# A change to a kernel

A Trainium2 kernel in Tile for eight cores. Each change is traced through the code before it is run; then its result is given, and at the end why.

## The inputs

From the reference program:

~~~python
kernel_name = 'mk_prb_d1_jaxref_r4_e89807'
_drawn_inputs = setup_float32
def setup_float32(seed: int=0):
    np.random.seed(seed)
    _w = jnp.asarray
    def _L0_attn_setup():
        import jax, jax.numpy as jnp
        import numpy as np
        B, T, D, H, R = (1, 1024, 256, 16, 64)
        HD = D // H
        STD = 0.02
        def _low_rank_proj(x, a, b):
            mid = jnp.einsum('btd,hdr->bhtr', x, a)
            return jnp.einsum('bhtr,hrd->bhtd', mid, b)
        key = jax.random.key(0)
        ks = jax.random.split(key, 8)
        return {'hidden_states': jax.random.normal(ks[0], (B, T, D), jnp.float32), 'q_a': STD * jax.random.normal(ks[1], (H, D, R), jnp.float32), 'q_b': STD * jax.random.normal(ks[2], (H, R, HD), jnp.float32), 'k_a': STD * jax.random.normal(ks[3], (H, D, R), jnp.float32), 'k_b': STD * jax.random.normal(ks[4], (H, R, HD), jnp.float32), 'v_w': STD * jax.random.normal(ks[5], (D, D), jnp.float32), 'v_b': jnp.zeros((D,), jnp.float32), 'o_w': STD * jax.random.normal(ks[6], (D, D), jnp.float32), 'o_b': jnp.zeros((D,), jnp.float32)}
    _L0_attn_in = _L0_attn_setup()
    def _L0_ffn_setup():
        import jax, jax.numpy as jnp
        import numpy as np
        N_EXPERT_CAPACITY = 2
        key = jax.random.key(0)
        k1, k2, k3, k4 = jax.random.split(key, 4)
        B, S, D, E, F = (8, 256, 256, 8, 512)
        x = jax.random.normal(k1, (B, S, D), dtype=jnp.float32)
        choice_w = jax.random.uniform(k2, (E, D), dtype=jnp.float32, minval=-1.0, maxval=1.0) * (1.0 / np.sqrt(D))
        w1 = jax.random.uniform(k3, (E, D, F), dtype=jnp.float32, minval=-1.0, maxval=1.0) * (1.0 / np.sqrt(D))
        w2 = jax.random.uniform(k4, (E, F, D), dtype=jnp.float32, minval=-1.0, maxval=1.0) * (1.0 / np.sqrt(F))
        return {'x': x, 'choice_w': choice_w, 'w1': w1, 'w2': w2}
    _L0_ffn_in = _L0_ffn_setup()
    _d = {'L0_attn_hidden_states': _L0_attn_in['hidden_states'], 'L0_attn_q_a': _L0_attn_in['q_a'], 'L0_attn_q_b': _L0_attn_in['q_b'], 'L0_attn_k_a': _L0_attn_in['k_a'], 'L0_attn_k_b': _L0_attn_in['k_b'], 'L0_attn_v_w': _L0_attn_in['v_w'], 'L0_attn_v_b': _L0_attn_in['v_b'], 'L0_attn_o_w': _L0_attn_in['o_w'], 'L0_attn_o_b': _L0_attn_in['o_b'], 'L0_ffn_choice_w': _L0_ffn_in['choice_w'], 'L0_ffn_w1': _L0_ffn_in['w1'], 'L0_ffn_w2': _L0_ffn_in['w2']}
    _x0 = _d['L0_attn_hidden_states']
    _d['L0_attn_hidden_states'] = jax.random.normal(jax.random.fold_in(jax.random.key(0), 1), (16, 512, 256), dtype=_x0.dtype)
    del _x0
    return _d
def setup_float32(seed=0):
    import zlib
    import numpy as np
    out = dict(_drawn_inputs(seed))
    spreads = {'L0_attn_v_b': (0.0, 0.292), 'L0_attn_o_b': (0.0, 0.1)}
    factors = {'L0_attn_q_a': 8.0,
     'L0_attn_q_b': 8.0,
     'L0_attn_k_a': 8.0,
     'L0_attn_k_b': 8.0,
     'L0_attn_v_w': 4.8}
    for name, (base, spread) in spreads.items():
        noise = np.random.default_rng([zlib.crc32(name.encode()), seed]).standard_normal(out[name].shape)
        drawn = base * np.exp(spread * noise) if base else spread * noise
        out[name] = jnp.asarray(drawn.astype(out[name].dtype))
    for name, factor in factors.items():
        out[name] = (out[name] * factor).astype(out[name].dtype)
    return out
def setup_inputs():
    return {k: jnp.asarray(v).astype(jnp.bfloat16) for k, v in setup_float32(0).items()}
~~~

## The kernel

This version passes the check below.

~~~python
from concourse.libnrt import PhysicalAddress
from concourse.replica_groups import get_dma_mask_from_physical, logical_to_physical_core_id
from itertools import chain
import concourse.bass as bass
import concourse.tile as tile
from concourse import mybir
from concourse.masks import make_identity
F32 = mybir.dt.float32
BF = mybir.dt.bfloat16
I32 = mybir.dt.int32
U16 = mybir.dt.uint16
ACT = mybir.ActivationFunctionType
ALU = mybir.AluOpType
AX = mybir.AxisListType
CORES = ("core_a", "core_b", "hbm")
SHIFT = 26.0
def input_shard_spec():
    return {"L0_attn_hidden_states": (CORES, None, None)}
def kernel(tc, ins, outs):
    nc = tc.nc
    V, A, G, PE, SY = nc.vector, nc.scalar, nc.gpsimd, nc.tensor, nc.sync
    x = ins["L0_attn_hidden_states"]
    out = outs[0]
    NB = 2
    with (
        tc.sbuf_pool(name="cst", bufs=1) as cst,
        tc.sbuf_pool(name="wrk", bufs=2) as wrk,
        tc.sbuf_pool(name="ptp", bufs=12) as ptp,
        tc.psum_pool(name="psc", bufs=2) as psc,
        tc.psum_pool(name="psm", bufs=2) as psm,
        tc.psum_pool(name="psy", bufs=1) as psy,
        tc.tile_pool(name="drm", bufs=1, space=bass.MemoryType.DRAM) as drm,
    ):
        def sb(shape, dt, name):
            return cst.tile(shape, dt, name=name)
        early_cm = tc.sbuf_pool(name="early", bufs=1)
        early = early_cm.__enter__()
        def eb(shape, dt, name):
            return early.tile(shape, dt, name=name)
        def mps(shape, dt, name="mps"):
            return psm.tile(shape, dt, name=name, tag="mps")
        epst = sb([128, 1], F32, "epst")
        V.memset(epst[:], 1e-5)
        warm = sb([128, 1], F32, "warm")
        A.activation(warm[:], epst[:], ACT.Sqrt)
        x_sb = sb([128, 8, 256], BF, "x_sb")
        aT = {(nm, g): eb([128, 1, 1024], BF, f"aT{nm}{g}") for nm in "kq" for g in range(2)}
        def load_aT(nm, g):
            src = ins[f"L0_attn_{nm}_a"][:, :, :].flatten().rearrange("(m c) -> m c", c=128)
            SY.dma_start_transpose(out=aT[nm, g][:], in_=src[1024 * g : 1024 * g + 1024, :])
        qb = eb([128, 16, 2, 16], BF, "qb")
        kb = eb([128, 16, 2, 16], BF, "kb")
        G.memset(kb[:], 0.0)
        G.memset(qb[:], 0.0)
        vw = eb([128, 2, 256], BF, "vw")
        owT = sb([128, 2, 256], BF, "owT")
        cw = eb([8, 256], BF, "cw")
        vb = sb([128, 2], BF, "vb")
        ob = sb([128, 256], BF, "ob")
        w1 = sb([128, 8, 2, 512], BF, "w1")
        w2 = sb([128, 8, 4, 256], BF, "w2")
        xv = x[:, :, :].rearrange("b (t p) d -> p (b t) d", p=128)
        SY.dma_start(out=x_sb[:, 0:4], in_=xv[:, 0:4])
        for nm, t_ in (("k", kb), ("q", qb)):
            src = ins[f"L0_attn_{nm}_b"][:, :, :].rearrange("h r e -> r h e")
            for hh in range(2):
                A.dma_start(out=t_[64 * hh : 64 * hh + 64, :, hh], in_=src)
            load_aT(nm, 0)
        SY.dma_start(out=x_sb[:, 4:8], in_=xv[:, 4:8])
        A.dma_start(out=cw[:], in_=ins["L0_ffn_choice_w"][:, :])
        SY.dma_start(out=vw[:], in_=ins["L0_attn_v_w"][:, :].rearrange("(a p) i -> p a i", p=128))
        xT = eb([128, 2, 1024], BF, "xT")
        for b in range(NB):
            SY.dma_start_transpose(out=xT[:, :, 512 * b : 512 * b + 512], in_=x[b])
        load_aT("k", 1)
        load_aT("q", 1)
        SY.dma_start_transpose(out=owT[:], in_=ins["L0_attn_o_w"][:, :])
        with nc.allow_non_contiguous_dma(reason="512-byte bias vector"):
            A.dma_start(out=vb[:], in_=ins["L0_attn_v_b"][:].rearrange("(a p) -> p a", p=128))
        SY.dma_start(out=ob[:], in_=ins["L0_attn_o_b"][:].partition_broadcast(128))
        for e in range(8):
            SY.dma_start(out=w1[:, e], in_=ins["L0_ffn_w1"][e].rearrange("(p h) f -> p h f", h=2))
        SY.dma_start(out=w2[:, 0:4], in_=ins["L0_ffn_w2"][0:4].rearrange("e (a p) d -> p e a d", p=128))
        SY.dma_start(out=w2[:, 4:8], in_=ins["L0_ffn_w2"][4:8].rearrange("e (a p) d -> p e a d", p=128))
        ip_i = sb([128, 1], I32, "ip_i")
        G.iota(ip_i[:], pattern=[[0, 1]], base=0, channel_multiplier=1)
        f_i = eb([128, 32], I32, "f_i")
        G.iota(f_i[:], pattern=[[1, 32]], base=0, channel_multiplier=0)
        wz = eb([128, 512], BF, "wz")
        V.memset(wz[:], 0.0)
        ident = sb([128, 128], BF, "ident")
        make_identity(nc, ident[:])
        tmp_i = sb([128, 1], I32, "tmp_i")
        maskO = sb([128, 1], F32, "maskO")
        maskE = sb([128, 1], F32, "maskE")
        tmp_i3 = sb([128, 1], I32, "tmp_i3")
        head4 = sb([128, 1], F32, "head4")
        mask4 = sb([128, 4], F32, "mask4")
        shb = sb([128, 1], F32, "shb")
        G.memset(shb[:], -SHIFT)
        vpad = sb([128, NB * 4, 16, 32], BF, "vpad")
        identf = sb([128, 128], F32, "identf")
        make_identity(nc, identf[:])
        ones = sb([128, 128], BF, "ones")
        G.memset(ones[:], 1.0)
        se_i = eb([128, 8], I32, "se_i")
        G.iota(se_i[:], pattern=[[-16, 8]], base=0, channel_multiplier=1)
        sel = sb([128, 2, 8], BF, "sel")
        G.memset(sel[:], 0.0)
        iota_p = sb([128, 1], F32, "iota_p")
        tmp_i2 = sb([128, 1], I32, "tmp_i2")
        c1 = sb([128, 1], F32, "c1")
        same8 = eb([128, 32], F32, "same8")
        bd_i = eb([128, 128], I32, "bd_i")
        G.iota(bd_i[:], pattern=[[1, 128]], base=128, channel_multiplier=-1)
        rep16 = sb([128, 128], BF, "rep16")
        cc_i = eb([128, 8], I32, "cc_i")
        G.iota(cc_i[:], pattern=[[1, 8]], base=0, channel_multiplier=0)
        s4 = eb([128, 2], I32, "s4")
        s4f = eb([128, 2], F32, "s4f")
        maskc = sb([128, 8], F32, "maskc")
        gt = sb([128, 8, 8, 2], BF, "gt")
        tk_i = eb([128, 4], I32, "tk_i")
        G.iota(tk_i[:], pattern=[[128, 4]], base=-256, channel_multiplier=1)
        q8 = eb([128, 1], I32, "q8")
        q8f = eb([128, 1], F32, "q8f")
        st = sb([128, 8, 6], F32, "st")
        mv = sb([128, 8, 2], F32, "mv")
        rstd = sb([128, 8], F32, "rstd")
        xn = sb([128, 8, 256], BF, "xn")
        va = sb([128, 8], F32, "va")
        si = sb([128, 8], I32, "si")
        sq = sb([128, 8], F32, "sq")
        def stats(i):
            V.bn_stats(st[:, i], x_sb[:, i])
            V.bn_aggr(mv[:, i], st[:, i])
        def newton(b):
            bs = slice(4 * b, 4 * b + 4)
            V.tensor_scalar(va[:, bs], mv[:, bs, 1], 1e-5, None, ALU.add)
            yield
            V.tensor_scalar(si[:, bs], va[:, bs].bitcast(I32), 1, None, ALU.logical_shift_right)
            yield
            V.tensor_scalar(rstd[:, bs].bitcast(I32), si[:, bs], -1.0, float(0x5F3759DF), ALU.mult, ALU.add)
            yield
            for _ in range(3):
                V.tensor_tensor(sq[:, bs], rstd[:, bs], rstd[:, bs], ALU.mult)
                yield
                V.scalar_tensor_tensor(sq[:, bs], sq[:, bs], -0.5, va[:, bs], ALU.mult, ALU.mult)
                yield
                V.scalar_tensor_tensor(rstd[:, bs], sq[:, bs], 1.5, rstd[:, bs], ALU.add, ALU.mult)
                yield
        def dsl(ap2, H):
            return ap2.rearrange("p (m h) -> p h m", h=2)[:, H]
        xnT = sb([128, 2, 1024], BF, "xnT")
        def xpose(src, dst, b, e0, e1):
            tp = mps([128, 2, 512], BF)
            for i in range(4):
                for H in range(2):
                    PE.transpose(tp[:, H, 128 * i : 128 * i + 128], dsl(src[:, b * 4 + i], H), ident[:])
            sl = slice(512 * b, 512 * b + 512)
            if e0 is e1 is A:
                A.copy(dst[:, :, sl], tp[:])
            else:
                for H, e in enumerate((e0, e1)):
                    if e is A:
                        A.copy(dst[:, H, sl], tp[:, H])
                    else:
                        V.tensor_copy(dst[:, H, sl], tp[:, H])
        WT = {}
        def w_fold(nm, g, tag, eng):
            b_ = kb if nm == "k" else qb
            wp = psy.tile([128, 8, 2, 16], F32, name="wp", tag=tag) if tag else mps([128, 8, 2, 16], F32)
            for h in range(8):
                PE.matmul(
                    wp[:, h],
                    lhsT=aT[nm, g][:, 0, 128 * h : 128 * h + 128],
                    rhs=b_[:, 8 * g + h],
                    start=True, stop=True,
                )
            w_ = sb([128, 2, 8, 16], BF, f"W{nm}{g}")
            src = wp[:].rearrange("p h a e -> p a h e")
            if eng is A:
                A.copy(w_[:], src)
            else:
                V.tensor_copy(w_[:], src)
            for H in range(2):
                WT[nm, g, H] = w_[:, H].rearrange("p h e -> p (h e)")
        qT = sb([128, 2, 1024], BF, "qT")
        kM = sb([128, 4, 2, 1024], BF, "kM")
        MORD = (0, 2, 1, 3)
        def proj_qk(b, g, qeng=None):
            for nm in ("k", "q"):
                pp = mps([128, 512], F32)
                for H in range(2):
                    PE.matmul(pp[:], lhsT=WT[nm, g, H], rhs=xnT[:, H, 512 * b : 512 * b + 512], start=(H == 0), stop=(H == 1))
                sl = slice(512 * b, 512 * b + 512)
                if nm == "q":
                    if qeng is A:
                        A.copy(qT[:, g, sl], pp[:])
                    else:
                        V.tensor_copy(qT[:, g, sl], pp[:])
                else:
                    kt = wrk.tile([128, 512], BF, name="kt")
                    A.copy(kt[:], pp[:])
                    for m in MORD:
                        V.tensor_scalar(kM[:, m, g, sl], kt[:], mask4[:, m : m + 1], None, ALU.mult)
        vT = sb([128, 2, 256], BF, "vT")
        def lps(shape, dt):
            return psy.tile(shape, dt, name="lps", tag="L")
        cwT = sb([128, 2, 8], BF, "cwT")
        sew = sb([128, 8], F32, "sew")
        order = tc.manual_schedule(
            engines={mybir.EngineType.PE, mybir.EngineType.Activation, mybir.EngineType.DVE, mybir.EngineType.Pool}
        )
        order.__enter__()
        V.tensor_scalar(tmp_i[:], ip_i[:], 16, None, ALU.bitwise_and)
        V.tensor_scalar(tmp_i3[:], ip_i[:], 4, 3, ALU.logical_shift_right, ALU.bitwise_and)
        V.tensor_scalar(tmp_i2[:], ip_i[:], 7, None, ALU.bitwise_and)
        V.tensor_scalar(q8[:], ip_i[:], 31, 3, ALU.bitwise_and, ALU.logical_shift_right)
        V.tensor_scalar(f_i[:], f_i[:], 3, None, ALU.logical_shift_right)
        V.tensor_scalar(maskO[:], tmp_i[:], 16.0, None, ALU.is_equal)
        V.tensor_scalar(maskE[:], tmp_i[:], 0.0, None, ALU.is_equal)
        V.tensor_copy(head4[:], tmp_i3[:])
        V.tensor_scalar(c1[:], tmp_i2[:], 1.0, None, ALU.add)
        V.tensor_copy(q8f[:], q8[:])
        for m in range(4):
            V.tensor_scalar(mask4[:, m : m + 1], head4[:], float(m), None, ALU.is_equal)
        V.tensor_scalar(same8[:], f_i[:], q8f[:], None, ALU.is_equal)
        dm = psc.tile([128, 2, 512], F32, name="dm", tag="sc")
        def warmup(n):
            for i in range(n):
                PE.matmul(dm[:, i % 2], lhsT=wz[:, 0:128], rhs=wz[:], start=True, stop=True, skip_group_check=True)
        warmup(10)
        for i in range(4):
            stats(i)
        A.activation(sq[:, 0:4], mv[:, 0:4, 1], ACT.Sqrt, bias=epst[:])
        V.reciprocal(rstd[:, 0:4], sq[:, 0:4])
        A.activation(warm[:], shb[:], ACT.Exp)
        w_fold("k", 0, "Y", A)
        for i in range(4):
            V.tensor_scalar(xn[:, i], x_sb[:, i], mv[:, i, 0:1], rstd[:, i : i + 1], ALU.subtract, ALU.mult)
        warmup(6)
        w_fold("q", 0, "L", A)
        xpose(xn, xnT, 0, A, V)
        proj_qk(0, 0, A)
        row_i = eb([128, 128, 8], I32, "row_i")
        G.iota(row_i[:], pattern=[[1, 128], [0, 8]], base=1, channel_multiplier=0)
        vp2 = vpad[:].rearrange("p t (h par) w -> p (t h) (par w)", par=2)
        G.memset(vp2[:, :, 16:48], 1.0)
        iotaE = sb([128, 128, 8], BF, "iotaE")
        G.tensor_copy(iotaE[:], row_i[:])
        rl = sb([128, 4, 32], F32, "rl")
        yT = sb([128, 2, NB, 512], BF, "yT")
        pts = {}
        Ls = {}
        us = {}
        late_cm = tc.sbuf_pool(name="late", bufs=1, reuse_waits="tile")
        def lb(shape, dt, name):
            return late.tile(shape, dt, name=name)
        units = [(b, g, qd, kind) for g in range(2) for b in range(NB) for kind in range(5) for qd in range(2)]
        def score(i):
            b, g, qd, kind = units[i]
            u = psc.tile([128, 2, 512], F32, name="u", tag="sc")
            pt = ptp.tile([128, 2, 512], BF, name="pt")
            us[i] = u, pt
            if kind < 2:
                items = [(0, kind, 0)]
            elif kind < 4:
                items = [(0, kind - 2, 1), (384, kind - 2, 3)]
            else:
                items = [(0, 0, 2), (256, 1, 2)]
            for c0, par, j in items:
                n = 512 - 128 * j
                for bank in range(2):
                    r = qd + 2 * bank
                    rows = slice(64 * bank, 64 * bank + 64)
                    PE.matmul(
                        u[:, bank, c0 : c0 + n],
                        lhsT=kM[rows, 2 * qd + par, g, 512 * b + 128 * j : 512 * b + 128 * j + 128],
                        rhs=qT[rows, g, 512 * b + 128 * j : 512 * b + 512],
                        start=True, stop=True, skip_group_check=True,
                    )
                    pts[b, g, r, par, j] = (pt, bank, c0)
        def expo(i):
            u, pt = us.pop(i)
            kind = units[i][3]
            A.activation(pt[:], u[:], ACT.Exp, bias=shb[:], scale=0.25)
            if kind < 2:
                aps = [(pt[:, :, 0:128], [[0, 2], [1, 128]])]
            elif kind < 4:
                aps = [(pt[:, :, 0:128], [[0, 2], [1, 128]]), (pt[:, :, 384:512], [[0, 2], [1, 128]])]
            else:
                blk = pt[:].rearrange("p a (c t) -> p a c t", c=2)[:, :, :, 0:128]
                aps = [(blk, [[0, 2], [0, 2], [1, 128]])]
            for blk, pat in aps:
                G.affine_select(out=blk, in_=blk, pattern=pat, compare_op=ALU.is_ge, fill=0.0, base=0, channel_multiplier=-1)
        def av(b, g):
            Y = {}
            for jps in (((0, 0),), ((0, 1),), ((1, 0), (3, 0)), ((1, 1), (3, 1)), ((2, 0), (2, 1))):
                for j, par in jps:
                    if j == 0:
                        Y[par] = psy.tile([128, 512], F32, name="Y", tag="YL"[par])
                    for r in range(4):
                        pt, bank, c0 = pts[b, g, r, par, j]
                        n = 512 - 128 * j
                        PE.matmul(
                            Y[par][32 * r : 32 * r + 32, 128 * j : 512],
                            lhsT=vpad[:, b * 4 + j, g * 8 + 2 * r + par],
                            rhs=pt[:, bank, c0 : c0 + n],
                            start=(j == 0), stop=(j == 2), skip_group_check=True,
                        )
                yield
            Ya = [wrk.tile([128, 512], BF, name=f"Ya{par}") for par in range(2)]
            A.copy(Ya[0][:], Y[0][:])
            V.tensor_copy(Ya[1][:], Y[1][:])
            yield
            ltp = mps([128, 4, 8], F32)
            for t in range(4):
                for par in range(2):
                    PE.matmul(ltp[:, t], lhsT=Ya[par][:, 128 * t : 128 * t + 128], rhs=sel[:, par], start=(par == 0), stop=(par == 1))
            rr = rl[:, 2 * b + g]
            V.reciprocal(rr, ltp[:].rearrange("p t c -> p (t c)"))
            rlb = wrk.tile([128, 4, 8, 16], BF, name="rlb")
            V.tensor_copy(rlb[:].rearrange("p t c e -> p (t c) e"), rr[:, :, None].to_broadcast([128, 32, 16]))
            yu = wrk.tile([128, 512], BF, name="yu")
            V.tensor_scalar(yu[:], Ya[1][:], maskO[:], None, ALU.mult)
            V.scalar_tensor_tensor(yu[:], Ya[0][:], maskE[:], yu[:], ALU.mult, ALU.add)
            yield
            R = mps([128, 512], F32)
            for t in range(4):
                PE.matmul(R[:, 128 * t : 128 * t + 128], lhsT=rlb[:, t].rearrange("p c e -> p (c e)"), rhs=ident[:], start=True, stop=True)
            V.tensor_tensor(yT[:, g, b], yu[:], R[:], ALU.mult)
            yield
        def g_vT():
            tpv = mps([128, 4, 128], BF)
            for H in range(2):
                for a in range(2):
                    PE.transpose(tpv[:, H * 2 + a], dsl(vw[:, a], H), ident[:])
            yield
            V.tensor_copy(vT[:].rearrange("p h (a o) -> p (h a) o", a=2), tpv[:])
        def g_w(nm):
            w_fold(nm, 1, None, V)
            yield
        def g_proj_v(b):
            for s2 in range(2):
                pp = mps([128, 2, 256], F32)
                for s in range(2):
                    t = b * 4 + s2 * 2 + s
                    for H in range(2):
                        PE.matmul(pp[:, s], lhsT=xnT[:, H, 128 * t : 128 * t + 128], rhs=vT[:, H], start=(H == 0), stop=(H == 1))
                t0 = b * 4 + s2 * 2
                src = pp[:].rearrange("p s (hp par e) -> p (s hp) par e", par=2, e=16)
                dst = vpad[:, t0 : t0 + 2].rearrange("p s (hp par) w -> p (s hp) (par w)", par=2)
                for par in range(2):
                    V.tensor_copy(dst[:, :, par * 48 : par * 48 + 16], src[:, :, par])
                yield
        def g_proj_qk(b, g):
            sl = slice(512 * b, 512 * b + 512)
            for nm in ("k", "q"):
                with tc.high_priority():
                    pp = mps([128, 512], F32)
                    for H in range(2):
                        PE.matmul(pp[:], lhsT=WT[nm, g, H], rhs=xnT[:, H, sl], start=(H == 0), stop=(H == 1))
                yield
                with tc.high_priority():
                    if nm == "q":
                        V.tensor_copy(qT[:, g, sl], pp[:])
                    else:
                        kt = wrk.tile([128, 512], BF, name="kt")
                        A.copy(kt[:], pp[:])
                        for m in MORD:
                            V.tensor_scalar(kM[:, m, g, sl], kt[:], mask4[:, m : m + 1], None, ALU.mult)
        def g_xnT1():
            tp = mps([128, 2, 512], BF)
            for i in range(4):
                for H in range(2):
                    PE.transpose(tp[:, H, 128 * i : 128 * i + 128], dsl(xn[:, 4 + i], H), ident[:])
            yield
            V.tensor_copy(xnT[:, :, 512:1024], tp[:])
        lg = eb([128, 8, 8], F32, "lg")
        t1 = eb([128, 8, 8], F32, "t1")
        m8 = sb([128, 8], F32, "m8")
        s8 = sb([128, 8], F32, "s8")
        prob = eb([128, 8, 8], F32, "prob")
        prep = eb([128, 4, 16, 8], F32, "prep")
        VV = eb([128, 512], F32, "VV")
        lo = sb([128, 1], F32, "lo")
        thr = sb([128, 1], F32, "thr")
        base = sb([128, 1], F32, "base")
        cnt = sb([128, 1], F32, "cnt")
        cnt32 = eb([128, 32], F32, "cnt32")
        junk32 = eb([128, 32], F32, "junk32")
        npz = sb([128, 1], F32, "npz")
        junk = eb([128, 512], BF, "junk")
        msk = eb([128, 512], F32, "msk")
        cum = eb([128, 512], F32, "cum")
        zer = eb([128, 512], BF, "zer")
        pos = eb([128, 512], BF, "pos")
        posT = sb([128, 4, 16], BF, "posT")
        posd = drm.tile([128, 512], BF, name="posd")
        def g_router():
            for i in range(4, 8):
                stats(i)
            tpc = lps([128, 2, 8], BF)
            for c in range(2):
                PE.transpose(tpc[:, c], cw[:, 128 * c : 128 * c + 128], ident[0:8, 0:8])
            V.tensor_copy(cwT[:], tpc[:])
            yield
            rp = lps([128, 9, 8], F32)
            for c in range(2):
                PE.matmul(rp[:, 8], lhsT=ones[:], rhs=cwT[:, c], start=(c == 0), stop=(c == 1))
            for i in range(4):
                for c in range(2):
                    PE.matmul(rp[:, i], lhsT=xT[:, c, 128 * i : 128 * i + 128], rhs=cwT[:, c], start=(c == 0), stop=(c == 1))
            n1 = newton(1)
            for _ in range(6):
                next(n1)
            yield
            for i in range(4, 8):
                for c in range(2):
                    PE.matmul(rp[:, i], lhsT=xT[:, c, 128 * i : 128 * i + 128], rhs=cwT[:, c], start=(c == 0), stop=(c == 1))
            next(n1)
            V.tensor_copy(sew[:], rp[:, 8])
            next(n1)
            V.tensor_tensor(t1[:], mv[:, :, 0:1].to_broadcast([128, 8, 8]), sew[:, None, :].to_broadcast([128, 8, 8]), ALU.mult)
            next(n1)
            V.tensor_tensor(lg[:], rp[:, 0:8], t1[:], ALU.subtract)
            for _ in n1:
                pass
            V.tensor_tensor(lg[:], lg[:], rstd[:, :, None].to_broadcast([128, 8, 8]), ALU.mult)
            for i in range(4, 6):
                V.tensor_scalar(xn[:, i], x_sb[:, i], mv[:, i, 0:1], rstd[:, i : i + 1], ALU.subtract, ALU.mult)
            V.tensor_reduce(m8[:], lg[:], AX.X, ALU.max)
            for i in range(6, 8):
                V.tensor_scalar(xn[:, i], x_sb[:, i], mv[:, i, 0:1], rstd[:, i : i + 1], ALU.subtract, ALU.mult)
            V.tensor_tensor(lg[:], lg[:], m8[:, :, None].to_broadcast([128, 8, 8]), ALU.subtract)
            yield
            A.activation(lg[:], lg[:], ACT.Exp)
            yield
            V.tensor_reduce(s8[:], lg[:], AX.X, ALU.add)
            V.reciprocal(s8[:], s8[:])
            V.tensor_tensor(prob[:], lg[:], s8[:, :, None].to_broadcast([128, 8, 8]), ALU.mult)
            pv = prob[:].rearrange("p (b t) e -> p t b e", b=2)
            for t in range(4):
                V.tensor_copy(prep[:, t].rearrange("p (b e) k -> p b e k", b=2), pv[:, t][:, :, :, None].to_broadcast([128, 2, 8, 8]))
            V.tensor_copy(gt[:, :, :, 0], prob[:])
            yield
            vps = lps([128, 512], F32)
            for t in range(4):
                PE.transpose(vps[:, 128 * t : 128 * t + 128], prep[:, t].rearrange("p r k -> p (r k)"), identf[:])
            V.tensor_copy(VV[:], vps[:])
            w = 1.0 / 9.0
            V.memset(lo[:], 0.0)
            V.tensor_scalar(thr[:], c1[:], w, lo[:], ALU.mult, ALU.add)
            yield
            NIT = 8
            for it in range(NIT):
                V.tensor_scalar(junk[:], VV[:], thr[:], None, ALU.is_ge, ALU.add, accum_out=cnt[:])
                yield
                V.transpose(cnt32[:], cnt[:].to_broadcast([128, 32]))
                V.scalar_tensor_tensor(junk32[:], cnt32[:], 127.5, same8[:], ALU.is_ge, ALU.mult, accum_out=npz[:])
                if it < NIT - 1:
                    V.tensor_scalar(base[:], c1[:], w / 9.0, lo[:], ALU.mult, ALU.add)
                    V.scalar_tensor_tensor(thr[:], npz[:], w, base[:], ALU.mult, ALU.add)
                V.scalar_tensor_tensor(lo[:], npz[:], w, lo[:], ALU.mult, ALU.add)
                w = w / 9.0
                yield
            V.tensor_scalar(msk[:], VV[:], lo[:], None, ALU.is_ge)
            V.tensor_tensor_scan(cum[:], msk[:], zer[:], 0.0, ALU.add, ALU.add)
            V.tensor_tensor(pos[:], cum[:], msk[:], ALU.mult)
            SY.dma_start(out=posd[:], in_=pos[:])
            yield
            ptps = mps([128, 4, 128], BF)
            for t in range(4):
                PE.transpose(ptps[:, t], pos[:, 128 * t : 128 * t + 128], ident[:])
            V.tensor_copy(posT[:], ptps[:].rearrange("p t (r k) -> p t r k", k=8)[:, :, :, 0])
            yield
        gsb = sb([128, 16], F32, "gsb")
        hTs = {}
        ohT = sb([128, 16, 512], BF, "ohT")
        def g_dispatch(b):
            oh = wrk.tile([128, 4, 128, 8], BF, name="oh", bufs=1)
            for t in range(4):
                V.tensor_tensor(oh[:, t], iotaE[:], posT[:, t, None, b * 8 : b * 8 + 8].to_broadcast([128, 128, 8]), ALU.is_equal)
                if t % 2:
                    yield
            gp = mps([128, 8, 2], F32)
            for e in range(8):
                for t in range(4):
                    PE.matmul(gp[:, e], lhsT=oh[:, t, :, e], rhs=gt[:, b * 4 + t, e], start=(t == 0), stop=(t == 3))
                if e == 3:
                    yield
            V.tensor_copy(gsb[:, b * 8 : b * 8 + 8], gp[:, :, 0])
            tc8 = wrk.tile([128, 8, 8], BF, name="tc8")
            V.tensor_tensor(tc8[:], gp[:, :, 1:2].to_broadcast([128, 8, 8]), maskc[:, None, :].to_broadcast([128, 8, 8]), ALU.mult)
            yield
            ip = mps([128, 64], F32)
            PE.matmul(ip[:], lhsT=rep16[:], rhs=tc8[:].rearrange("p e c -> p (e c)"), start=True, stop=True)
            idx = wrk.tile([128, 64], U16, name="idx")
            V.tensor_scalar(idx[:], ip[:], 256.0, 2.0, ALU.add, ALU.mult)
            yield
            for q in range(2):
                G.indirect_copy(
                    xin[:, b, 4 * q : 4 * q + 4].rearrange("p e s h -> p (e s) h"),
                    xnI[:, b],
                    idx[:, 32 * q : 32 * q + 32],
                    True,
                )
            yield
        def g_h(e):
            hT = late.tile([128, 4, 256], BF, name=f"hT{e}")
            hp = psc.tile([128, 4, 256], F32, name="hp", tag="sc")
            for f in range(4):
                for H in range(2):
                    PE.matmul(hp[:, f], lhsT=w1[:, e, H, 128 * f : 128 * f + 128], rhs=xin[:, :, e, :, H], start=(H == 0), stop=(H == 1))
            yield
            A.activation(hT[:], hp[:], ACT.Silu)
            hTs[e] = hT
        bias = sb([128, 256], F32, "bias")
        xb = sb([128, 8, 256], F32, "xb")
        def g_bias():
            vbb = wrk.tile([128, 2, 128], BF, name="vbb", bufs=1)
            V.tensor_copy(vbb[:], vb[:, :, None].to_broadcast([128, 2, 128]))
            yield
            bps = mps([128, 256], F32)
            for gi in range(2):
                PE.matmul(bps[:], lhsT=vbb[:, gi], rhs=owT[:, gi], start=(gi == 0), stop=(gi == 1))
            V.tensor_tensor(bias[:], bps[:], ob[:], ALU.add)
            yield
        def g_ohT():
            def bc(c):
                t_ = wrk.tile([128, 4, 512], BF, name="posbc")
                SY.dma_start(out=t_[:], in_=posd[:].rearrange("(r k) t -> r k t", k=8)[4 * c : 4 * c + 4, 0].partition_broadcast(128))
                return t_
            nxt = [bc(0), bc(1)]
            yield
            for c in range(4):
                cur = nxt.pop(0)
                for i in range(4):
                    V.tensor_scalar(ohT[:, 4 * c + i], cur[:, i], iota_p[:], None, ALU.is_equal)
                    if i == 1:
                        yield
                if c < 2:
                    nxt.append(bc(c + 2))
                yield
        def g_const():
            V.tensor_scalar(iota_p[:], ip_i[:], 1.0, None, ALU.add)
            for par in range(2):
                V.tensor_scalar(sel[:, par, par::2], se_i[:, par::2], 16.0 - 32.0 * par, None, ALU.is_equal)
            V.tensor_scalar(bd_i[:], bd_i[:], 15, None, ALU.bitwise_and)
            V.tensor_scalar(rep16[:], bd_i[:], 0.0, None, ALU.is_equal)
            yield
            V.tensor_scalar(s4[:, 0:1], ip_i[:], 4, None, ALU.logical_shift_right)
            V.tensor_copy(s4f[:, 0:1], s4[:, 0:1])
            V.tensor_scalar(maskc[:], cc_i[:], s4f[:, 0:1], None, ALU.is_equal)
            V.tensor_copy(gt[:, :, :, 1].rearrange("p (b t) e -> p b t e", b=2), tk_i[:, None, :, None].to_broadcast([128, 2, 4, 8]))
            yield
        G.memset(zer[:], 0.0)
        xnI = sb([128, 2, 512, 2], BF, "xnI")
        def steps(gen, at):
            return [gen, list(at)]
        router = g_router()
        its = [8, 9, 11, 13, 15, 16, 18, 19]
        pqk = {10: steps(g_proj_qk(1, 0), [6, 7, 7]), 20: steps(g_proj_qk(0, 1), [13, 14, 15]), 30: steps(g_proj_qk(1, 1), [20, 21, 22])}
        last = steps(av(1, 1), [34, 36, 38, 39])
        plan = [
            steps(router, [0, 1, 2, 3, 4, 5, 6] + its + [20, 22]),
            steps(g_vT(), [1, 2]),
            pqk[10],
            pqk[20],
            pqk[30],
            steps(g_xnT1(), [4, 5]),
            steps(g_proj_v(0), [3, 6]),
            steps(g_proj_v(1), [9, 10]),
            steps(chain(g_w("k"), g_w("q")), [10, 11]),
            steps(av(0, 0), [8, 9, 10, 11, 12, 12, 14, 17]),
            steps(av(1, 0), [14, 15, 17, 19, 21, 21, 23, 26]),
            steps(av(0, 1), [24, 25, 27, 29, 31, 31, 33, 36]),
            last,
            steps(g_const(), [10, 17]),
            steps(g_bias(), [20, 22]),
            steps(router, its),
            steps(g_dispatch(0), [23, 24, 26, 27, 29, 30]),
            steps(g_dispatch(1), [28, 29, 31, 32, 34, 35]),
        ]
        score(0)
        for i in range(40):
            if i + 1 in pqk:
                for _ in pqk[i + 1][0]:
                    pass
            if i + 1 < 40:
                score(i + 1)
            expo(i)
            if i == 22:
                for _ in router:
                    pass
                early_cm.__exit__(None, None, None)
                late = late_cm.__enter__()
                xin = lb([128, 2, 8, 128, 2], BF, "xin")
            if i in (8, 10):
                b = i // 2 - 4
                G.tensor_copy(xnI[:, b], xnT[:, :, 512 * b : 512 * b + 512].rearrange("p h t -> p t h"))
            for gen, at in plan:
                for _ in range(at.count(i)):
                    next(gen, None)
        for gen, _ in plan:
            if gen is not last[0]:
                for _ in gen:
                    pass
        for i in range(8):
            G.tensor_tensor(xb[:, i], x_sb[:, i], bias[:], ALU.add)
        hs = chain(*[g_h(e) for e in range(8)])
        next(hs)
        for _ in last[0]:
            next(hs, None)
        for _ in hs:
            pass
        order.__exit__(None, None, None)
        for _ in g_ohT():
            pass
        every = [w1[:, 2 * i : 2 * i + 2].rearrange("p e h f -> p (e h f)").rearrange("p (r d) -> p r d", r=8) for i in range(4)]
        every += [t_.rearrange("p g t -> p (g t)").rearrange("p (r d) -> p r d", r=8) for t_ in (qT[:], kM[:, 0], kM[:, 1], kM[:, 2])]
        mine = [lb([128, 256], BF, f"mine{i}") for i in range(8)]
        y = lb([128, 8, 2, 256], BF, "y")
        outv = out[:, :, :].rearrange("(r b) (t p) d -> b t p r d", b=2, p=128)
        with tc.collective(replica_groups=[list(range(8))], shared_outs=[w1[:], qT[:], kM[:]], sems=8) as cc:
            for b in range(NB):
                for eh in range(2):
                    yp = psc.tile([128, 4, 256], F32, name="yp", tag="sc")
                    for e4 in range(4):
                        e = eh * 4 + e4
                        for f in range(4):
                            PE.matmul(yp[:, e4], lhsT=hTs[e][:, f, 128 * b : 128 * b + 128], rhs=w2[:, e, f], start=(f == 0), stop=(f == 3))
                    for e4 in range(4):
                        e = eh * 4 + e4
                        g_ = gsb[:, b * 8 + e : b * 8 + e + 1]
                        A.activation(y[:, e, b], yp[:, e4], ACT.Copy, scale=g_)
                for t in range(4):
                    i = b * 4 + t
                    op = mps([128, 256], F32)
                    for g in range(2):
                        PE.matmul(op[:], lhsT=yT[:, g, b, 128 * t : 128 * t + 128], rhs=owT[:, g], start=(g == 0), stop=False)
                    for e in range(8):
                        PE.matmul(op[:], lhsT=ohT[:, b * 8 + e, 128 * t : 128 * t + 128], rhs=y[:, e, b], start=False, stop=(e == 7))
                    V.tensor_tensor(mine[i][:], op[:], xb[:, i], ALU.add)
            for arm in tc.SwitchCoreId([mybir.EngineType.Pool, mybir.EngineType.SP], n=128):
                rank = arm.logical % 8
                node = arm.pa.node_id
                root = PhysicalAddress.from_phys(logical_to_physical_core_id(arm.logical - rank, node), node_id=node)
                for i in range(8):
                    cc.remote_dma(
                        every[i][:, rank], mine[i][:], remote_sem=cc.sems[i], pid=root.pnc, routing_id=root.rid,
                        dma_engine_mask=get_dma_mask_from_physical(int(arm), root.phys),
                    )
                if rank == 0:
                    for i in range(8):
                        n = 0
                        for r in range(8):
                            src = logical_to_physical_core_id(arm.logical + r, node)
                            n += get_dma_mask_from_physical(src, root.phys).bit_count()
                        cc.wait_inc(cc.sems[i], n, acquire=[every[i]])
                        SY.dma_start(out=outv[i // 4, i % 4], in_=every[i])
        late_cm.__exit__(None, None, None)
~~~

## The check

Each version is built for the chip and then run in the instruction-level simulator with its race detector on. The run must end, and the outputs must be finite and agree with the reference within bounds. A version can fail by a data race, a semaphore race, a deadlock, NaN or inf, wrong values, a read of memory that it has not written, or a refusal by the build. The simulator fills memory that was never written with NaN and refuses most reads of bytes that still belong to an earlier tile. Tile gives a tile its slot at its first write; tiles of one tag take their slots in the order in which the code first writes them, while other ready work may be reordered; a deadlock over slots is found when the kernel is built. The race detector takes semaphore waits and drains, with what follows from them, as order. Queue order serves between TensorE's matmuls and transposes, except in the row-tile case below; on another engine it does not order a compute instruction's write after an earlier compute instruction's read, whatever the distance. It also counts as data races, when nothing orders them, two engines on one PSUM bank and 32-partition quadrant, reads included; two matmuls from different row tiles of one tiling mode into one bank and quadrant; and two Pool instructions in which different Q7 cores both read or both write the same 16 partitions, the cores being counted from each operand's start partition. A wait on an engine's compute instruction covers its earlier compute instructions. Most reads of SBUF or PSUM bytes last written under another tensor's name are refused, padding included.

## Change 1, to the kernel above

~~~diff
--- before.py
+++ after.py
@@ -351,8 +351,7 @@
                 t0 = b * 4 + s2 * 2
                 src = pp[:].rearrange("p s (hp par e) -> p (s hp) par e", par=2, e=16)
                 dst = vpad[:, t0 : t0 + 2].rearrange("p s (hp par) w -> p (s hp) (par w)", par=2)
-                for par in range(2):
-                    V.tensor_copy(dst[:, :, par * 48 : par * 48 + 16], src[:, :, par])
+                V.tensor_copy(dst.rearrange("p x (c e) -> p x c e", c=4)[:, :, 0::3], src)
                 yield
         def g_proj_qk(b, g):
             sl = slice(512 * b, 512 * b + 512)
@@ -369,7 +368,10 @@
                         kt = wrk.tile([128, 512], BF, name="kt")
                         A.copy(kt[:], pp[:])
                         for m in MORD:
-                            V.tensor_scalar(kM[:, m, g, sl], kt[:], mask4[:, m : m + 1], None, ALU.mult)
+                            if g == 1 and m in (1, 3):
+                                G.tensor_tensor(kM[:, m, g, sl], kt[:], mask4[:, m : m + 1].to_broadcast([128, 512]), ALU.mult)
+                            else:
+                                V.tensor_scalar(kM[:, m, g, sl], kt[:], mask4[:, m : m + 1], None, ALU.mult)
         def g_xnT1():
             tp = mps([128, 2, 512], BF)
             for i in range(4):
@@ -560,28 +562,28 @@
         def steps(gen, at):
             return [gen, list(at)]
         router = g_router()
-        its = [8, 9, 11, 13, 15, 16, 18, 19]
-        pqk = {10: steps(g_proj_qk(1, 0), [6, 7, 7]), 20: steps(g_proj_qk(0, 1), [13, 14, 15]), 30: steps(g_proj_qk(1, 1), [20, 21, 22])}
+        its = [11, 13, 14, 16, 18, 19, 21, 23]
+        pqk = {10: steps(g_proj_qk(1, 0), [6, 7, 7]), 20: steps(g_proj_qk(0, 1), [13, 15, 16]), 30: steps(g_proj_qk(1, 1), [22, 24, 25])}
         last = steps(av(1, 1), [34, 36, 38, 39])
         plan = [
-            steps(router, [0, 1, 2, 3, 4, 5, 6] + its + [20, 22]),
-            steps(g_vT(), [1, 2]),
+            steps(g_vT(), [0]),
+            steps(router, [0, 1, 2, 6, 7, 9, 10]),
             pqk[10],
             pqk[20],
             pqk[30],
-            steps(g_xnT1(), [4, 5]),
+            steps(g_xnT1(), [4]),
             steps(g_proj_v(0), [3, 6]),
-            steps(g_proj_v(1), [9, 10]),
-            steps(chain(g_w("k"), g_w("q")), [10, 11]),
+            steps(g_proj_v(1), [11, 12]),
+            steps(chain(g_w("k"), g_w("q")), [9, 10]),
             steps(av(0, 0), [8, 9, 10, 11, 12, 12, 14, 17]),
             steps(av(1, 0), [14, 15, 17, 19, 21, 21, 23, 26]),
             steps(av(0, 1), [24, 25, 27, 29, 31, 31, 33, 36]),
             last,
-            steps(g_const(), [10, 17]),
+            steps(g_const(), [12, 20]),
             steps(g_bias(), [20, 22]),
-            steps(router, its),
-            steps(g_dispatch(0), [23, 24, 26, 27, 29, 30]),
-            steps(g_dispatch(1), [28, 29, 31, 32, 34, 35]),
+            steps(router, [u for u in its for _ in range(2)] + [25, 27]),
+            steps(g_dispatch(0), [28, 29, 31, 32, 34, 35]),
+            steps(g_dispatch(1), [32, 33, 35, 36, 38, 39]),
         ]
         score(0)
         for i in range(40):
@@ -591,18 +593,18 @@
             if i + 1 < 40:
                 score(i + 1)
             expo(i)
-            if i == 22:
-                for _ in router:
-                    pass
-                early_cm.__exit__(None, None, None)
-                late = late_cm.__enter__()
-                xin = lb([128, 2, 8, 128, 2], BF, "xin")
             if i in (8, 10):
                 b = i // 2 - 4
                 G.tensor_copy(xnI[:, b], xnT[:, :, 512 * b : 512 * b + 512].rearrange("p h t -> p t h"))
             for gen, at in plan:
                 for _ in range(at.count(i)):
                     next(gen, None)
+            if i == 27:
+                for _ in router:
+                    pass
+                early_cm.__exit__(None, None, None)
+                late = late_cm.__enter__()
+                xin = lb([128, 2, 8, 128, 2], BF, "xin")
         for gen, _ in plan:
             if gen is not last[0]:
                 for _ in gen:
~~~

### Trace

**Step 1. The hunks.**
- Hunk 1 (`g_proj_v`): two PSUM-to-SBUF copies into `vpad` become one, with a four-dimensional pattern.
- Hunk 2 (`g_proj_qk`): for `g == 1` and m in (1, 3), the masked `kM` write moves from Vector to Pool. It touches `kt` (tag `kt`, 2 slots), `mask4` and `kM`.
- Hunk 3 (plan): step positions change for `router`, `g_vT`, `g_xnT1`, `g_proj_v(1)`, `g_w`, `g_const`, both dispatches and two `pqk` entries. It touches `vT`, `xnT`, tags `mps` and `L`.
- Hunk 4: the exit of `early` and the entry of `late` with `xin` move from i=22, before the plan steps, to i=27, after them.

**Step 2. Does the single `vpad` copy write the same bytes?** `vpad[:, t0:t0+2]` is [128, 2, 16, 32], and the rearrange gives [128, 16, 64]. Splitting 64 as c=4, e=16 and taking `0::3` keeps c=0 and c=3, columns 0:16 and 48:64. The old loop wrote `par * 48 : par * 48 + 16`, which is 0:16 and 48:64. `src` is [128, 16, 2, 16], so the shapes agree. The output is bf16 in SBUF, and the one tensor input is in PSUM, which the Trainium skill's PSUM page permits for VectorE. Columns 16:48 still come from `G.memset(vp2[:, :, 16:48], 1.0)`. Nothing is lost here.

**Step 3. Is the Pool multiply legal?** `G.tensor_tensor(kM[:, m, g, sl], kt[:], mask4[...].to_broadcast([128, 512]), ALU.mult)` has all three operands in SBUF, so the bar on GpSimd touching PSUM is not met. The dtypes are bf16, bf16 and fp32. The mask holds 0 or 1, so the product is exact. All operands start at partition 0, so core k keeps to partitions 16k to 16k+15 on each side. `mask4` is written before the loop. Tile derives the wait on `A.copy(kt[:], pp[:])` and the later wait of the score matmuls. This closes.

**Step 4. Router count.** `its` has eight entries, each now doubled in one list. Old: 7 + 8 + 2 in the first entry plus 8 in the second, 25. New: 7 + 16 + 2 = 25. The generator yields at cwT, rp, lg, Exp, prob, thr (6), then 16 times in the search, then after `posd` and after `ptps`: 24. The 25th step ends it. `xn[:, 4:8]` is written in the third segment, at i=2, before `g_xnT1` at i=4. On tag `L`, `vps` is written and read at i=9; `Y[1]` of `av(0, 0)` is also first written at i=9, but later in plan order. This closes.

**Step 5. Does moving the pool swap break a user of `early` or `late`?** `g_const` finishes its early tiles at i=20, `g_w` at 10, and the router at 25. The first reference to `xin` is the sixth segment of `g_dispatch(0)`, at i=35, after the entry at 27. `posT` is written at i=25, before the first `oh` at 28. `sel` is written at i=12, before `ltp` at i=14. These close.

**Step 6. Does `g_vT` still finish in time with `[0]`?** The generator runs four transposes into `tpv = mps([128, 4, 128], BF)`, then `yield`, then `V.tensor_copy(vT[:]..., tpv[:])`. The loop does `for _ in range(at.count(i)): next(gen, None)`. With `[1, 2]` there were two calls, the second running the copy. With `[0]`, `at.count(0)` is 1 and every other count is 0. The generator therefore stops at its yield. The next place that advances it is `for gen, _ in plan: ... for _ in gen: pass`, after all 40 trips.

**Step 7. Does anything read `vT` earlier?** `steps(g_proj_v(0), [3, 6])` runs at i=3: `PE.matmul(pp[:, s], lhsT=xnT[...], rhs=vT[:, H], ...)`. No line has written `vT` by then; the only writer is the copy left behind the yield. This is a read of unwritten memory.

**Step 8. Same question for `g_xnT1` with `[4]`.** It too has `yield` between its transposes and `V.tensor_copy(xnT[:, :, 512:1024], tp[:])`. One call at i=4 does the transposes only. Readers of the upper half follow: `g_proj_qk(1, 0)` at i=6 with `sl` = 512:1024, `G.tensor_copy(xnI[:, 1], ...)` at i=10, and `g_proj_v(1)` at 11. The only earlier writer of `xnT` is `xpose(xn, xnT, 0, A, V)`, which covers 0:512. A second unwritten read.

**Step 9. What do the postponed copies do to the slots of `mps`?** `psm` has `bufs=2`, and every `mps` tile shares one tag.
- i=0: `tpv` takes one slot. Its last access is the postponed copy.
- i=3: `pp` of `g_proj_v(0)` takes the other; its Vector copy follows at once and frees it.
- i=4: `tp` of `g_xnT1` takes that freed slot. Its last access is also postponed.
- i=6: `pqk[10]` comes before `g_proj_v(0)` in the plan and asks for a third tile, `pp = mps([128, 512], F32)`, at its first matmul.

Both slots are then held until two Vector copies traced after the loop.

**Step 10. Can those Vector copies run early?** The section lies between `order.__enter__()` and `order.__exit__`, with PE, Activation, DVE and Pool in the manual schedule, so DVE keeps the written order. Ahead of the postponed `vT` copy stand, at i=7, the `V.tensor_scalar(kM[:, m, g, sl], kt[:], ...)` of `g_proj_qk(1, 0)`. Those need `A.copy(kt[:], pp[:])`, which needs the matmul waiting for the slot. The chain is closed: matmul waits on slot, slot on the postponed copy, that copy on earlier DVE work, that work on the matmul. No printed line releases either tile sooner. `tc.high_priority()` does not add a slot.

**Step 11. Weighing.** Two faults follow from the one-entry lists. The unwritten `vT` read at i=3 precedes the slot cycle in program order, but bytes never written show up when the simulator runs. The slot cycle is certain under the fixed order and is a matter of allocation, which the check settles when the kernel is built, before any simulation. How the builder treats a read of a tile that has no slot yet is not shown by these lines; that leaves some room for a report of an unwritten read instead. The forecast is a deadlock over the two `mps` slots at build, with the unwritten read the second candidate.

Verdict before the run: it deadlocks (chance of passing: 3 in 100).

### Result

The version deadlocked.

~~~text
concourse.bass_interp.DeadlockException: Deadlock detected!
Tile mps_486 (needed by I-487, InstMatmult from kernel.py::362) is waiting for a slot of tag 'mps' (without tag= or offset=, a tile's tag is its name) of pool 'psm' (bufs=2); all of that tag's slots are held by mps_365, mps_458.
If the tiles on a line above must be live at the same time, raise bufs= for their tag or give some of them another tag.
Core 0, ins I-488, InstMatmult from kernel.py::362 deadlocked waiting for instruction I-487, InstMatmult from kernel.py::362 to start in instruction I-488
Core 0, ins I-490, InstMatmult from kernel.py::350 deadlocked waiting for instruction I-488, InstMatmult from kernel.py::362 to start in instruction I-490
Core 0, ins I-490, InstMatmult from kernel.py::350 deadlocked waiting for instruction I-487, InstMatmult from kernel.py::362 to start in instruction I-490
Core 0, ins I-491, InstMatmult from kernel.py::350 deadlocked waiting for instruction I-490, InstMatmult from kernel.py::350 to start in instruction I-491
Core 0, ins I-492, InstMatmult from kernel.py::350 deadlocked waiting for instruction I-491, InstMatmult from kernel.py::350 to start in instruction I-492
Core 0, ins I-493, InstMatmult from kernel.py::350 deadlocked waiting for instruction I-492, InstMatmult from kernels/tile_own_c
~~~

## Trying a fix

Steps 9 and 10 found this fault: the message's `mps_486`, whose matmul I-487 waits, is the `pp` of `g_proj_qk(1, 0)`, and holders `mps_365` and `mps_458` are `tpv` and `tp`. Both one-entry lists, `[0]` and `[4]`, need a second call before i=6.

~~~diff
--- before.py
+++ after.py
@@ -567,10 +567,10 @@
         last = steps(av(1, 1), [34, 36, 38, 39])
         plan = [
-            steps(g_vT(), [0]),
+            steps(g_vT(), [0, 1]),
             steps(router, [0, 1, 2, 6, 7, 9, 10]),
             pqk[10],
             pqk[20],
             pqk[30],
-            steps(g_xnT1(), [4]),
+            steps(g_xnT1(), [4, 5]),
             steps(g_proj_v(0), [3, 6]),
             steps(g_proj_v(1), [11, 12]),
~~~

The `vT` copy now comes at i=1 and the upper `xnT` copy at i=5, before their readers at i=3 and i=6, so both slots and both unwritten reads are cured. Recounted through i=39, at most one `mps` tile stays open when another is first written; `Y`, `L` and the single `oh` slot also close in order. The remaining risk is the Pool multiply with mixed dtypes or a fault hidden behind the deadlock; it looks small. Chance of passing: 88 in 100.

The patched version passed the check.

The run confirms that one further call each for `g_vT`, at i=1, and `g_xnT1`, at i=5, lets the whole program pass; the patched version was not run on a chip. The patch cures the fault for the check and gives up only the two one-entry lists. No run tested the `vpad` or Pool hunk alone.

## Why change 1 failed

The rule that decides comes from the check's terms and the code: a third live tile of a two-slot tag waits until an older one has had its last access, and under the manual schedule that access keeps its written place. Before the change `[1, 2]` and `[4, 5]` gave each generator the call past its `yield`, so both tiles were released before the request at i=6.

On a chip. The build stops while the instructions are being ordered, so no program exists and nothing reaches a chip.

The trace in hindsight. The forecast was right, and steps 9 and 10 decided it: two held slots and a third request at i=6, then the ring that the fixed order closes.

The result settles the doubt of step 11: the build stopped over the slots, and no unwritten read was reported first. The unwritten reads of `vT` (step 7) and of the upper half of `xnT` (step 8) follow from the printed code but were not run.

Step 10 rests partly on how `tc.manual_schedule` holds the DVE order, whose code is not printed. The blocked list, as far as it is printed, shows only TensorE matmuls queued one behind another.

To carry over. When a change alters the step list of a generator that yields between the first write and the last access of a tile, count the calls against the yields, and count the tiles of that tag still live at each later request against `bufs`.
